# Bidirectional attention, linear projection and a top-1 routed expert feed-forward layer

A Trainium2 kernel in raw Bass, and a series of changes to it. Each change is traced through the code, then its result is given.

Rows are handled in `T` turns and context columns in `NG` pieces of at most 1024; `router_operand` fills half of `x2T` from one 512-column bank, which makes `H` 4 and `T` 8, and the pieces run from 0 to 6. In each turn the tensor engine forms scores, the vector engine copies them to `S` and finds row maxima, the scalar engine takes exponentials into `Pf`, and each piece is split into a high and a low half-precision part in `Phl` or `Ptail`. The sync queue transposes these parts by DMA, and the tensor engine accumulates the weighted context. After the turn loop the attended rows are transposed in four groups (`TURNS`), copied into `aT`, multiplied by `cT` into `caT`, projected, normalised, routed, scattered by expert and run through the expert layers. Counting semaphores order all of this across the queues, so each wait names the number of increments it needs.

## The inputs

The reference program's inputs, by name, type and shape:

~~~text
x: float32 [1, 1024, 128]
ctx_1024: float32 [1, 6404, 128]
L0_xattn_w_cq: float32 [128]
L0_xattn_b_cq: float32 []
L0_xattn_w_c: float32 [128]
L0_xattn_b_c: float32 []
L0_xattn_w_q: float32 [128]
L0_xattn_b_q: float32 []
L0_xattn_W_l: float32 [128, 512]
L0_xattn_b_l: float32 [128]
L0_ffn_wr: float32 [128, 8]
L0_ffn_br: float32 [8]
L0_ffn_w1: float32 [8, 128, 512]
L0_ffn_b1: float32 [8, 512]
L0_ffn_w2: float32 [8, 512, 128]
L0_ffn_b2: float32 [8, 128]
~~~

## The kernel

This version passes the check below. Parts that the changes do not touch are left out, as marked.

~~~python
import concourse.bass as bass
from concourse import mybir
from contextlib import ExitStack
import math
F32 = mybir.dt.float32
F16 = mybir.dt.float16
I32 = mybir.dt.int32
ACT = mybir.ActivationFunctionType
ALU = mybir.AluOpType
AX = mybir.AxisListType
P = 128
def build(nc, x, ctxT, ctx, w_cq, w_c, w_q, b3, wlT, b_l, wr, br, w1, b1, w2, b2, out):
    N, D = x.shape
    Q = ctx.shape[0]
    E, _, F = w1.shape
    T = N // P
    QT = -(-Q // P)
    QF = Q // P
    QTAIL = Q - QF * P
    QP = QT * P
    FC = F // P
    CH = 512
    NCH = -(-Q // CH)
    GR = 2 * CH
    NG = -(-Q // GR)
    TW = GR // P
    TAILP = QP - (NG - 1) * GR
    GS = 16.0
    LIFT = 14 * math.log(2.0)
    EPS = 1e-5
    NB = T + E - 1
    ROUTE_CONSTS = 17
    ROW = 2 * D + 1
    NOWHERE = 1 << 20
    RING = 3
    XRE = E * F + (F + D) + (F + D) // 2
    LAG = 4
    def cols(k, size):
        return k * size, min((k + 1) * size, Q)
    def tiles(e):
        return range(e * TW, min((e + 1) * TW, QT))
    es = ExitStack()
    with es:
        def sb(name, shape, dt=F32):
            return es.enter_context(nc.sbuf_tensor(name, shape, dt))
        def sem(name):
            return es.enter_context(nc.semaphore(name))
# ... lines 48 to 53 left out
        w2p = sb("w2p", [P, 2, E * F], F16)
        qTh = sb("qTh", [P, Q], F16)
        qTl = sb("qTl", [P, Q], F16)
        qn = sb("qn", [P, QT, 2, D], F16)
        S = sb("S", [P, Q])
# ... lines 59 to 61 left out
        PT = sb("PT", [P, 2 * QT, P], F16)
# ... lines 63 to 94 left out
        wrs = sb("wrs", [P, E])
        brs = sb("brs", [P, E])
        stageN = PT[:, :, :].rearrange("p j c -> p (j c)").bitcast(F32)
        x_re = stageT[:, XRE:XRE + N].rearrange("p (t d) -> p t d", d=D)
        b12 = stageT[:, XRE + N:XRE + N + (F + D) // 2].bitcast(F16)
        pick = stageT[:, E * F:E * F + E * P // 2].bitcast(F16).rearrange("p (e w) -> p e w", w=P)
        before = sb("before", [P, P], F16)
        ones16 = sb("ones16", [P, P], F16)
        iota_e = sb("iota_e", [P, E])
        ints = sb("ints", [P, NB * E], I32)
        kedge = sb("kedge", [P, E, T])
        slot_no = sb("slot_no", [P, NB, E])
        tri = sb("tri", [P, E, E])
        token = sb("token", [P, T], I32)
        ids = sb("ids", [P, RING], I32)
        aT, caT = qTh[:, 0:2 * N].bitcast(F32), qTh[:, 2 * N:4 * N].bitcast(F32)
        pay = qTl[:, 0:2 * T * ROW].bitcast(F32).rearrange("p (t w) -> p t w", w=ROW)
        at = [0]
        def carve(n, dt=F32):
            at[0] += n
            return S[:, at[0] - n:at[0]].bitcast(dt) if dt != F32 else S[:, at[0] - n:at[0]]
        xblk = carve(RING * D).rearrange("p (r d) -> p r d", d=D)
        rest = carve(NB * (D + 1)).rearrange("p (b w) -> p b w", w=D + 1)
        hf = carve(RING * F).rearrange("p (r f) -> p r f", f=F)
        more = carve(E * T).rearrange("p (a b) -> p a b", b=T)
        rank = carve(T * E).rearrange("p (a b) -> p a b", b=E)
        rsc = carve(T * E).rearrange("p (a b) -> p a b", b=E)
        cand = carve(T * E).rearrange("p (a b) -> p a b", b=E)
        past = carve(NB * E).rearrange("p (a b) -> p a b", b=E)
        oneh = carve(T * E // 2, F16).rearrange("p (a b) -> p a b", b=E)
        nblk, sblk, eblk = carve(E), carve(E), carve(E)
        posf, rmx, bexpf = carve(T), carve(T), carve(NB)
        pos, bexp = carve(T, I32), carve(NB, I32)
        empty = Phl[:, 2, :, :].rearrange("p a w -> p (a w)").bitcast(F32)[:, 0:ROW]
        Pc = Phl[:, :, :, :].rearrange("p r a w -> p (r a w)")
        hp = Pc[:, 0:RING * 2 * F].rearrange("p (r a f) -> p r a f", r=RING, a=2)
        xTp = Pc[:, RING * 2 * F:RING * 2 * F + RING * 2 * P].rearrange("p (r a w) -> p r a w", r=RING, a=2)
        x2n = pay[:, :, 0:D]
        x1 = pay[:, :, D:2 * D]
        x2T = Pf[:, 0, 0:N]
        yf = stageT[:, 0:RING * D].rearrange("p (r d) -> p r d", d=D)
# ... lines 136 to 139 left out
        psS = [es.enter_context(nc.psum_tensor(f"psS{i}", [P, GR], F32)) for i in range(3)]
        psX = es.enter_context(nc.psum_tensor("psX", [P, CH], F32))
        psT = [psS[2][:, 0:CH], psS[2][:, CH:GR], psX]
        psO = es.enter_context(nc.psum_tensor("psO", [P, CH], F32))
# ... lines 144 to 153 left out
        w1_landed = sem("w1_landed")
        w2_landed = sem("w2_landed")
        out_landed = sem("out_landed")
        consts_ready = sem("consts_ready")
# ... lines 158 to 223 left out
        xs = nc.dram_tensor("rows_by_expert", [NB * P, ROW], F32).ap()
# ... lines 225 to 228 left out
        H = T // 2
        GROUPS = ((0, H), (H, T - 1), (T - 1, T))
        TURNS = ((0, H), (H, T - 2), (T - 2, T - 1), (T - 1, T))
        aT_psum = [psS[2][:, 0:CH], psS[2][:, CH:GR], psS[2][:, CH:GR], psO[:, 0:P]]
        z_psum = [psS[0][:, 0:CH], psS[1][:, 0:CH], psO[:, P:P + D]]
        x2T_psum = [psS[2][:, 0:CH], psS[2][:, CH:GR]]
        router_psum = psS[0][:, CH:CH + T * E]
        rank_psum, count_psum = psS[0][:, 0:T * E], psS[1][:, 0:E]
        POOL_LOW = (3, 5)
        DVE_LOW = [n for n in range(NG) if n not in POOL_LOW]
        def ctx_rows(n):
            j0, j1 = n * 8, min(n * 8 + 8, QT)
            return stageN[:, j0 * D:j1 * D].rearrange("p (j d) -> p j d", d=D), j0, j1
        LOW_POOL = (3,)
        LOW_DVE = [e for e in range(NG) if e not in LOW_POOL]
        def wait_low(eng, t, e):
            if isinstance(t, int) and t == T - 1:
                eng.wait_ge(low_done, t * len(LOW_DVE) + e + 1)
            elif e in LOW_POOL:
                eng.wait_ge(low_pool_done, t * len(LOW_POOL) + LOW_POOL.index(e) + 1)
            else:
                eng.wait_ge(low_done, t * len(LOW_DVE) + LOW_DVE.index(e) + 1)
        def piece(e):
            n, w = len(tiles(e)), cols(e, GR)[1] - e * GR
            buf = Phl[:, e % 3, :, :] if e < NG - 1 else Ptail[:, :, :]
            return (buf.rearrange("p a w -> p (a w)"), buf[:, 0, 0:w], buf[:, 1, 0:w],
                    PT[:, 2 * e * TW:2 * e * TW + 2 * n, :])
        @block.sync
        def _(sp):
            sp.dma_start(x_sb[:, :, :], x.rearrange("(t p) d -> p t d", p=P)).then_inc(x_landed, 16)
            for n in range(NG):
                a, b = cols(n, GR)
                sp.dma_start(stageT[:, a:b], ctxT[:, a:b]).then_inc(qT_landed[n], 16)
            for n in range(NG):
# ... lines 263 to 269 left out
            sp.dma_start(xs.rearrange("(k p) w -> p k w", p=P),
                         empty[:, :].unsqueeze(1).broadcast_to([P, NB, ROW])).then_inc(slots_emptied, 16)
            sp.wait_ge(qTl_ready, len(DVE_LOW))
            sp.wait_ge(qTl_pool_ready, len(POOL_LOW))
            sp.dma_start(stageT[:, 0:E * F].rearrange("p (e f) -> p e f", f=F),
                         w1.rearrange("e h f -> h e f")).then_inc(w1_landed, 16)
# ... lines 276 to 279 left out
            def transpose(t, e, has_prev):
                wait_low(sp, t, e)
                if has_prev:
                    sp.wait_ge(pv_done, (t - 1) * NG + e + 1)
                else:
                    sp.wait_ge(qn_ready, e + 1)
                src, _, _, dst = piece(e)
                sp.dma_start_transpose(dst, src).then_inc(pT_landed[e], 16)
            for t in range(T):
                for e in range(NG):
                    transpose(t, e, t > 0)
                if t == T // 2 - 1:
                    sp.wait_ge(w_low, T // 2)
                    sp.dma_start(stageT[:, 0:E * F].rearrange("p (e k d) -> p e k d", k=FC, d=D),
                                 w2.rearrange("e (k p) d -> p e k d", p=P)).then_inc(w2_landed, 16)
            sp.wait_ge(rows_sent, 16 * T)
            for i in range(RING):
                sp.dma_start(xblk[:, i, :], xs[i * P:(i + 1) * P, 0:D]).then_inc(x_blk_landed[i], 16)
            sp.dma_start(rest[:, :, :],
                         xs.rearrange("(b p) w -> p b w", p=P)[:, :, D:ROW]).then_inc(rest_landed, 16)
            with sp.Fori(0, NB // RING - 1) as k:
                for i in range(RING):
                    sp.wait_ge(xT_in_psum, k * RING + i + 1)
                    sp.dma_start(xblk[:, i, :],
                                 xs[bass.ds((k * RING + RING + i) * P, P), 0:D]).then_inc(x_blk_landed[i], 16)
        NSMALL = 6
        NLATE = 2
        @block.gpsimd
        def _(pool):
            nc.gpsimd.memset(idf[:, :], 0.0).then_inc(consts_ready, 1)
            nc.gpsimd.memset(ones[:, :], 1.0).then_inc(consts_ready, 1)
            pool.wait_ge(consts_ready, 2)
            nc.gpsimd.affine_select(out=idf[:, :], in_=idf[:, :], compare_op=ALU.not_equal, fill=1.0, base=0,
                                    pattern=[[-1, P]], channel_multiplier=1).then_inc(consts_ready, 1)
            nc.gpsimd.memset(stageN[:, QF * D:QT * D], 0.0).then_inc(tail_zeroed, 1)
            nc.gpsimd.memset(Ptail[:, :, :], 0.0).then_inc(consts_ready, 1)
            nc.gpsimd.memset(empty[:, :], 0.0).then_inc(empty_ready, 1)
            pool.wait_ge(empty_ready, 1)
            nc.gpsimd.iota(empty[:, 2 * D:ROW].bitcast(I32), pattern=[[0, 1]], base=NOWHERE,
                           channel_multiplier=0).then_inc(empty_ready, 1)
            for n in POOL_LOW:
                a, b = cols(n, GR)
                pool.wait_ge(qTh_ready, n + 1)
                nc.gpsimd.tensor_tensor(qTl[:, a:b], stageT[:, a:b], qTh[:, a:b],
                                        ALU.subtract).then_inc(qTl_pool_ready, 1)
            for n in range(NG):
                pool.wait_ge(qnh_ready, n + 1)
                src, j0, j1 = ctx_rows(n)
                nc.gpsimd.tensor_tensor(qn[:, j0:j1, 1, :], src, qn[:, j0:j1, 0, :],
                                        ALU.subtract).then_inc(qn_ready, 1)
            step = [0]
            def then(ins):
                step[0] += 1
                ins.then_inc(route_consts, 1)
                pool.wait_ge(route_consts, step[0])
            def numbers(dst, n, pattern, base=0):
                then(nc.gpsimd.iota(ints[:, 0:n], pattern=pattern, base=base, channel_multiplier=0))
                then(nc.gpsimd.tensor_copy(dst, ints[:, 0:n]))
# ... lines 338 to 344 left out
            then(nc.gpsimd.affine_select(out=before[:, :], in_=ones16[:, :], compare_op=ALU.is_gt, fill=0.0, base=0,
                                         pattern=[[1, P]], channel_multiplier=-1))
            then(nc.gpsimd.iota(token[:, :], pattern=[[P, T]], base=0, channel_multiplier=1))
            pool.wait_ge(b12_landed, 64)
            then(nc.gpsimd.memset(b12[:, :], 0.0))
            then(nc.gpsimd.tensor_copy(b12[0:E, :], b12f[0:E, :]))
            then(nc.gpsimd.tensor_copy(b12t[32:32 + E, :], b12f[32:32 + E, :]))
            nc.gpsimd.tensor_tensor(b12[32:32 + E, :], b12f[32:32 + E, :], b12t[32:32 + E, :],
                                    ALU.subtract).then_inc(b12_ready, 1)
            pool.wait_ge(b12_ready, 1)
            then(nc.gpsimd.memset(pick[:, :, :], 0.0))
            for r in (0, 32):
                then(nc.gpsimd.affine_select(out=pick[:, :, :], in_=pick[:, :, :], compare_op=ALU.not_equal, fill=1.0,
                                             base=-r, pattern=[[-1, E], [0, P]], channel_multiplier=1))
            WC = E * F // (T // 2)
            def beside(t, first, parts, landed, last=False):
                at = (t - first) * WC
                if not last:
                    at = pool.snap(at, min_val=0, max_val=E * F - WC)
                for e in LOW_POOL if not last else ():
                    pool.wait_ge(high_done, t * NG + e + 1)
                    _, hi, lo, _ = piece(e)
                    nc.gpsimd.tensor_tensor(lo, Pf[:, e % 3, 0:hi.shape[1]], hi,
                                            ALU.subtract).then_inc(low_pool_done, 1)
                src = stageT[:, bass.ds(at, WC)]
                pool.wait_ge(landed, 16)
                nc.gpsimd.tensor_copy(parts[:, 0, bass.ds(at, WC)], src).then_inc(w_high, 1)
                pool.wait_ge(w_high, t + 1)
                nc.gpsimd.tensor_tensor(parts[:, 1, bass.ds(at, WC)], src,
                                        parts[:, 0, bass.ds(at, WC)], ALU.subtract).then_inc(w_low, 1)
            pool.wait_ge(x_re_landed, 16)
            pool.wait_ge(small_landed, 16 * NSMALL)
            nc.gpsimd.tensor_tensor(x_re, x_re, blr[:, :].unsqueeze(1).broadcast_to([P, T, D]),
                                    ALU.add).then_inc(x_re_ready, 1)
            with pool.Fori(0, T // 2) as t:
                beside(t, 0, w1p, w1_landed)
            with pool.Fori(T // 2, T - 1) as t:
                beside(t, T // 2, w2p, w2_landed)
            beside(T - 1, T // 2, w2p, w2_landed, last=True)
            pool.wait_ge(x2n_ready, T)
            nc.gpsimd.tensor_copy(pay[:, :, 2 * D:ROW].bitcast(I32), token[:, :].unsqueeze(2)).then_inc(tokens_ready, 1)
            pool.wait_ge(tokens_ready, 1)
            pool.wait_ge(slots_emptied, 16)
            pool.wait_ge(pos_ready, 1)
            for t in range(T):
                pool.indirect_dma_start(out=xs, out_offset=bass.IndirectOffsetOnAxis(ap=pos[:, t:t + 1], axis=0),
                                        in_=pay[:, t, :], in_offset=None).then_inc(rows_sent, 16)
            for b in range(NB):
                i = b % RING
                pool.wait_ge(y_ready, b + 1)
                pool.indirect_dma_start(out=out, out_offset=bass.IndirectOffsetOnAxis(ap=ids[:, i:i + 1], axis=0),
                                        in_=yf[:, i, :], in_offset=None, bounds_check=N - 1,
                                        oob_is_err=False).then_inc(y_landed[i], 16)
            for i in range(RING):
                pool.wait_ge(y_landed[i], 16 * (NB // RING))
        @block.scalar
        def _(act):
# ... lines 402 to 407 left out
            def deviation(n, t0, t1):
                act.wait_ge(var_ready, n)
                nc.scalar.activation(sc1[:, t0:t1], sc2[:, t0:t1], ACT.Sqrt).then_inc(sqrt_ready, 1)
            deviation(1, 0, T)
            for n in range(NG):
                a, b = cols(n, GR)
                act.wait_ge(qT_landed[n], 16)
                nc.scalar.copy(qTh[:, a:b], stageT[:, a:b]).then_inc(qTh_ready, 1)
            for n in range(NG):
                act.wait_ge(qn_landed[n], 16)
# ... lines 418 to 421 left out
            def exp_piece(t, e):
                a, b = cols(e, GR)
                if e == 0:
                    act.wait_ge(negb_ready, t + 1)
                if e >= 3:
                    wait_low(act, t, e - 3)
                elif not isinstance(t, int):
                    wait_low(act, t - 1, (NG - 1, 4, 5)[e])
                nc.scalar.activation(Pf[:, e % 3, 0:b - a], S[:, a:b], ACT.Exp, bias=negb[:, bass.ds(t, 1)],
                                     accum_out=Lp[:, bass.ds(t * NG + e, 1)]).then_inc(exp_done, 1)
            def high(t, e, has_prev):
                act.wait_ge(exp_done, t * NG + e + 1)
                if e == NG - 1 and has_prev:
                    act.wait_ge(pT_landed[e], 16 * t)
                elif e == NG - 1:
                    act.wait_ge(consts_ready, 4)
                elif e == 2 and not has_prev:
                    act.wait_ge(slots_emptied, 16)
                elif e >= 3:
# ... lines 441 to 445 left out
            def step(t, has_prev):
                for e in range(NG):
                    exp_piece(t, e)
                    high(t, e, has_prev)
# ... lines 450 to 464 left out
            def x_high(b, i):
                act.wait_ge(xT_in_psum, b + 1)
                if not isinstance(b, int) or b >= RING:
                    act.wait_ge(h_in_psum, b - RING + 1)
                nc.scalar.copy(xTp[:, i, 0, :], psXT[i][:, 0:P]).then_inc(xT_high, 1)
            def hidden(b, i):
                act.wait_ge(h_in_psum, b + 1)
                if not isinstance(b, int) or b >= RING:
                    act.wait_ge(h_low, b - RING + 1)
                    act.wait_ge(y_in_psum, b - RING + 1)
                nc.scalar.activation(hf[:, i, :], psH[i], ACT.Gelu).then_inc(gelu_done, 1)
                act.wait_ge(gelu_done, b + 1)
                nc.scalar.copy(hp[:, i, 0, :], hf[:, i, :]).then_inc(h_high, 1)
# ... lines 478 to 487 left out
        def _(dve):
            chain = [0]
            def link(ins):
                chain[0] += 1
                ins.then_inc(dve_chain, 1)
                dve.wait_ge(dve_chain, chain[0])
            norms = [0]
            def statistics(src, t0, t1):
                for t in range(t0, t1):
                    last = nc.vector.bn_stats(out=st[:, t, :], in_=src[:, t, :])
                link(last)
                for t in range(t0, t1):
                    last = nc.vector.bn_aggr(out=mv[:, t, :], in_=st[:, t, :])
                link(last)
            def normalise(src, dst, t0, t1, done):
                r = slice(t0, t1)
# ... lines 504 to 528 left out
            def low_qT(n):
                a, b = cols(n, GR)
                dve.wait_ge(qTh_ready, n + 1)
                nc.vector.tensor_tensor(qTl[:, a:b], stageT[:, a:b], qTh[:, a:b],
                                        ALU.subtract).then_inc(qTl_ready, 1)
            def scores(u, n, has_prev):
                a, b = cols(n, GR)
                dve.wait_ge(scores_in_psum, u * NG + n + 1)
                if has_prev:
                    dve.wait_ge(exp_done, (u - 1) * NG + n + 1)
                    if n == 0:
                        dve.wait_ge(negb_ready, u)
                nc.vector.tensor_scalar(out=S[:, a:b], in0=psS[n % 3][:, 0:b - a], scalar1=1.0 / GS, scalar2=None,
                                        op0=ALU.mult, op1=ALU.max,
                                        accum_out=mxp[:, n:n + 1]).then_inc(scores_out, 1)
            def row_max(u):
                dve.wait_ge(scores_out, (u + 1) * NG)
                nc.vector.tensor_reduce(out=mx[:, bass.ds(u, 1)], in_=mxp[:, :], axis=AX.X,
                                        op=ALU.max).then_inc(max_parts, 1)
                dve.wait_ge(max_parts, u + 1)
                nc.vector.tensor_scalar(negb[:, bass.ds(u, 1)], mx[:, bass.ds(u, 1)], -1.0, LIFT,
                                        ALU.mult, ALU.add).then_inc(negb_ready, 1)
            def low(t, e):
                if e in LOW_POOL and not (isinstance(t, int) and t == T - 1):
                    return
                dve.wait_ge(high_done, t * NG + e + 1)
                _, hi, lo, _ = piece(e)
                nc.vector.tensor_tensor(lo, Pf[:, e % 3, 0:hi.shape[1]], hi, ALU.subtract).then_inc(low_done, 1)
            def attended(t, odd):
                nc.vector.tensor_reduce(out=Ls[:, :], in_=Lp[:, bass.ds(t * NG, NG)], axis=AX.X,
                                        op=ALU.add).then_inc(o_small, 1)
                dve.wait_ge(o_small, 3 * t + 1)
                nc.vector.reciprocal(Li[:, :], Ls[:, :]).then_inc(o_small, 1)
                dve.wait_ge(o_small, 3 * t + 2)
                dve.wait_ge(pv_done, (t + 1) * NG)
                nc.vector.tensor_scalar(otmp[:, :], psA[odd][:, 0:D], Li[:, :], None, ALU.mult).then_inc(o_small, 1)
                dve.wait_ge(o_small, 3 * t + 3)
                nc.vector.scalar_tensor_tensor(out=a_sb[:, bass.ts(t, D)], in0=psA[odd][:, D:2 * D], scalar=Li[:, :],
                                               in1=otmp[:, :], op0=ALU.mult, op1=ALU.add).then_inc(o_out, 1)
            def step(t, odd, has_prev, has_next):
                for e in range(NG):
                    if e == LAG and has_prev:
                        attended(t - 1, 1 - odd)
                    if has_next:
                        scores(t + 1, e, True)
                    low(t, e)
                if has_next:
                    row_max(t + 1)
# ... lines 577 to 583 left out
            step(0, 0, False, True)
            with dve.Fori(1, T - 2, 2) as t:
                step(t, 1, True, True)
                step(t + 1, 0, True, True)
            def transposed(g):
                t0, t1 = TURNS[g]
                a, b = t0 * P, t1 * P
                dve.wait_ge(scores_in_psum, T * NG)
                dve.wait_ge(aT_in_psum, g + 1)
                link(nc.vector.tensor_copy(aT[:, a:b], aT_psum[g][:, 0:b - a]))
                nc.vector.tensor_tensor(caT[:, a:b], aT[:, a:b], cT[:, a:b], ALU.mult).then_inc(caT_ready, 1)
            def residual(g):
                dve.wait_ge(x_re_ready, 1)
                t0, t1 = GROUPS[g]
                dve.wait_ge(z_in_psum, g + 1)
                dve.wait_ge(scores_in_psum, T * NG)
                link(nc.vector.tensor_tensor(x1[:, t0:t1, :],
                                             z_psum[g][:, 0:(t1 - t0) * D].rearrange("p (t d) -> p t d", d=D),
                                             x_re[:, t0:t1, :], ALU.add))
            def router_operand(h):
                dve.wait_ge(x2T_in_psum, h + 1)
                nc.vector.tensor_copy(x2T[:, h * H * P:(h + 1) * H * P], x2T_psum[h][:, :]).then_inc(x2T_ready, 1)
            dve.wait_ge(row_term_in_psum, 1)
            link(nc.vector.tensor_tensor(Mrow[:, :], mx[:, :], psS[0][:, 0:T], ALU.add))
            nc.vector.tensor_reduce(out=m1[:, :], in_=Mrow[:, :], axis=AX.X, op=ALU.max).then_inc(m1_ready, 1)
            low(T - 1, 0)
            dve.wait_ge(m1T_in_psum, 1)
            nc.vector.tensor_reduce(out=m2[:, :], in_=psS[1][0:1, 0:P], axis=AX.X, op=ALU.max).then_inc(m2_ready, 1)
            transposed(0)
            low(T - 1, 1)
            dve.wait_ge(top_in_psum, 1)
            nc.vector.tensor_scalar(nM[:, :], psS[0][:, CH:CH + 1], -1.0, None, ALU.mult).then_inc(nM_ready, 1)
            transposed(1)
            low(T - 1, 2)
            low(T - 1, 3)
            attended(T - 2, 0)
            low(T - 1, 4)
            dve.wait_ge(q2c_in_psum, 1)
            link(nc.vector.reciprocal(Bi[:, :], psS[1][:, CH:CH + 1]))
            link(nc.vector.tensor_tensor(q2c[:, :], psS[0][:, CH:CH + 1], Bi[:, :], ALU.mult))
            dve.wait_ge(late_landed, 16 * NLATE)
            nc.vector.scalar_tensor_tensor(out=wc2[:, :], in0=wl[:, 3, :], scalar=q2c[:, :], in1=wl[:, 0, :],
                                           op0=ALU.mult, op1=ALU.add).then_inc(wc2_ready, 1)
            low(T - 1, 5)
            transposed(2)
            low(T - 1, 6)
            residual(0)
            statistics(x1, 0, H)
            normalise(x1, x2n, 0, H, x2n_ready)
            residual(1)
            statistics(x1, H, T - 1)
            attended(T - 1, 1)
            transposed(3)
            router_operand(0)
            residual(2)
            statistics(x1, T - 1, T)
            normalise(x1, x2n, H, T, x2n_ready)
            router_operand(1)
            dve.wait_ge(router_in_psum, 1)
            link(nc.vector.tensor_tensor(rsc[:, :, :], router_psum.rearrange("p (t e) -> p t e", e=E),
                                         brs[:, :].unsqueeze(1).broadcast_to([P, T, E]), ALU.add))
            link(nc.vector.tensor_reduce(out=rmx[:, :], in_=rsc[:, :, :], axis=AX.X, op=ALU.max))
            link(nc.vector.tensor_tensor(cand[:, :, :], rsc[:, :, :],
                                         rmx[:, :].unsqueeze(2).broadcast_to([P, T, E]), ALU.is_lt))
            dve.wait_ge(route_consts, ROUTE_CONSTS)
            iob = iota_e[:, :].unsqueeze(1).broadcast_to([P, T, E])
            link(nc.vector.scalar_tensor_tensor(out=cand[:, :, :], in0=cand[:, :, :], scalar=float(E), in1=iob,
                                                op0=ALU.mult, op1=ALU.add))
# ... lines 652 to 672 left out
            def x_low(b, i):
                dve.wait_ge(xT_high, b + 1)
                nc.vector.tensor_tensor(xTp[:, i, 1, :], psXT[i][:, 0:P], xTp[:, i, 0, :],
                                        ALU.subtract).then_inc(xT_low, 1)
            def hidden_low(b, i):
                dve.wait_ge(h_high, b + 1)
                nc.vector.tensor_tensor(hp[:, i, 1, :], hf[:, i, :], hp[:, i, 0, :], ALU.subtract).then_inc(h_low, 1)
            def finish(b, i):
                dve.wait_ge(y_in_psum, b + 1)
                nc.vector.tensor_tensor(yt[:, i, :], psY[i][:, 0:D], rest[:, bass.ds(b, 1), 0:D], ALU.add)\
                    .then_inc(y_part, 1)
                dve.wait_ge(y_part, b + 1)
                nc.vector.tensor_copy(ids[:, i:i + 1], rest[:, bass.ds(b, 1), D:D + 1].bitcast(I32))
                nc.vector.tensor_tensor(yf[:, i, :], psY[i][:, D:2 * D], yt[:, i, :], ALU.add).then_inc(y_ready, 1)
# ... lines 687 to 706 left out
        def _(pe):
            pe.wait_ge(consts_ready, 3)
            for t in range(T):
                pe.wait_ge(c_ready, t + 1)
                last = nc.tensor.transpose(psT[t // 4][:, (t % 4) * P:(t % 4 + 1) * P], c_sb[:, t, :], idf[:, :])
                if t % 4 == 3:
                    last.then_inc(cT_in_psum, 1)
            def scores(u, c, has_prev):
                a, b = cols(c, CH)
# ... lines 716 to 726 left out
                if c % 2 == 1 or c == NCH - 1:
                    last.then_inc(scores_in_psum, 1)
            def weighted(t, odd, e, has_prev):
                pe.wait_ge(pT_landed[e], 16 * (t + 1))
                if not has_prev:
                    pe.wait_ge(qn_ready, e + 1)
                if has_prev and e == 0 and (not isinstance(t, int) or t > 1):
                    pe.wait_ge(o_out, t - 1)
                n = len(tiles(e))
                for i, j in enumerate(tiles(e)):
                    nc.tensor.matmul(psA[odd][:, 0:2 * D], PT[:, 2 * e * TW + i, :],
                                     qn[:, j, :, :].rearrange("p a d -> p (a d)"),
                                     start=(j == 0), stop=False, skip_group_check=True)
                    last = nc.tensor.matmul(psA[odd][:, 0:D], PT[:, 2 * e * TW + n + i, :], qn[:, j, 0, :],
                                            start=False, stop=(j == QT - 1), skip_group_check=True)
                last.then_inc(pv_done, 1)
            def step(t, odd, has_prev, has_next):
                for e in range(NG):
                    if has_next:
                        for c in range(2 * e, min(2 * e + 2, NCH)):
                            scores(t + 1, c, True)
                    if e >= LAG:
                        weighted(t, odd, e - LAG, has_prev)
                    elif has_prev:
                        weighted(t - 1, 1 - odd, NG - LAG + e, True)
# ... lines 752 to 760 left out
            with pe.Fori(1, T - 2, 2) as t:
                step(t, 1, True, True)
                step(t + 1, 0, True, True)
            def turn_a(g):
                t0, t1 = TURNS[g]
                pe.wait_ge(o_out, t1)
                if g == 2:
                    pe.wait_ge(caT_ready, 2)
                for t in range(t0, t1):
                    last = nc.tensor.transpose(aT_psum[g][:, (t - t0) * P:(t - t0 + 1) * P],
                                               a_sb[:, t * D:(t + 1) * D], idf[:, :])
                last.then_inc(aT_in_psum, 1)
            def linear_a(g):
                t0, t1 = TURNS[g]
                pe.wait_ge(caT_ready, g + 1)
                if g < 2:
                    pe.wait_ge(nM_ready, 1)
                pe.wait_ge(late_landed, 16 * NLATE)
                for t in range(t0, t1):
                    k = t // H if t < T - 1 else 2
                    dst = z_psum[k][:, (t - GROUPS[k][0]) * D:(t - GROUPS[k][0] + 1) * D]
                    r = slice(t * P, (t + 1) * P)
                    nc.tensor.matmul(dst, aT[:, r], wl[:, 1, :], start=(t == GROUPS[k][0]), stop=False,
                                     skip_group_check=True)
                    nc.tensor.matmul(dst, caT[:, r], wl[:, 2, :], start=False, stop=False, skip_group_check=True)
            def linear_c(g):
                t0, t1 = GROUPS[g]
                pe.wait_ge(wc2_ready, 1)
                for t in range(t0, t1):
                    last = nc.tensor.matmul(z_psum[g][:, (t - t0) * D:(t - t0 + 1) * D], cT[:, t * P:(t + 1) * P],
                                            wc2[:, :], start=False, stop=(t == t1 - 1), skip_group_check=True)
                last.then_inc(z_in_psum, 1)
            def turn_x2(h):
                pe.wait_ge(x2n_ready, (h + 1) * H)
                for t in range(h * H, (h + 1) * H):
                    last = nc.tensor.transpose(x2T_psum[h][:, (t - h * H) * P:(t - h * H + 1) * P], x2n[:, t, :],
                                               idf[:, :])
                last.then_inc(x2T_in_psum, 1)
            def router(h):
                pe.wait_ge(x2T_ready, h + 1)
                for t in range(h * H, (h + 1) * H):
                    last = nc.tensor.matmul(router_psum[:, t * E:(t + 1) * E], x2T[:, t * P:(t + 1) * P], wrs[:, :],
                                            start=True, stop=True)
                if h == 1:
                    last.then_inc(router_in_psum, 1)
            pe.wait_ge(scores_out, T * NG)
            nc.tensor.matmul(psS[0][:, 0:T], ones[0:3, :], b3r[:, :], start=True, stop=False, skip_group_check=True)
            for t in range(T):
                last = nc.tensor.matmul(psS[0][:, t:t + 1], cT[:, t * P:(t + 1) * P], vecs[:, 2:3],
                                        start=False, stop=(t == T - 1), skip_group_check=True)
            last.then_inc(row_term_in_psum, 1)
            turn_a(0)
            turn_a(1)
            pe.wait_ge(m1_ready, 1)
            nc.tensor.transpose(psS[1][0:1, 0:P], m1[:, :], idf[:, :]).then_inc(m1T_in_psum, 1)
# ... lines 816 to 825 left out
            for t in range(T):
                nc.tensor.matmul(psS[0][:, CH:CH + 1], c_sb[:, t, :], eb[:, t:t + 1], start=(t == 0), stop=(t == T - 1))
            nc.tensor.matmul(psS[1][:, CH:CH + 1], ones[:, :], es1[:, :], start=True, stop=True)\
                .then_inc(q2c_in_psum, 1)
            weighted(T - 1, 1, 0, True)
            weighted(T - 1, 1, 1, True)
            turn_a(2)
            linear_c(0)
            weighted(T - 1, 1, 2, True)
            weighted(T - 1, 1, 3, True)
            linear_a(2)
            linear_c(1)
            for e in (4, 5, 6):
                weighted(T - 1, 1, e, True)
            turn_x2(0)
            turn_a(3)
            linear_a(3)
            linear_c(2)
            router(0)
            turn_x2(1)
            router(1)
            pe.wait_ge(chosen_ready, 1)
            nc.tensor.matmul(rank_psum, before[:, :], oneh[:, :, :].rearrange("p t e -> p (t e)"),
                             start=True, stop=False, skip_group_check=True)
            for t in range(T - 1):
                nc.tensor.matmul(rank_psum[:, (t + 1) * E:T * E], ones16[:, :],
                                 oneh[:, t, :].unsqueeze(1).broadcast_to([P, T - 1 - t, E]),
                                 start=False, stop=(t == T - 2), skip_group_check=True)
            for t in range(T):
                last = nc.tensor.matmul(count_psum, ones16[:, :], oneh[:, t, :], start=(t == 0), stop=(t == T - 1))
            last.then_inc(ranks_in_psum, 1)
            def turn(lap, i):
                pe.wait_ge(x_blk_landed[i], 16 * (lap + 1))
                b = lap * RING + i
                ago = (1, 3, 2)[i]
                if not isinstance(b, int) or b >= ago:
                    pe.wait_ge(xT_low, b - ago + 1)
                nc.tensor.transpose(psXT[i][:, 0:P], xblk[:, i, :], idf[:, :]).then_inc(xT_in_psum, 1)
            expert_reg = [pe.alloc_register(f"expert{j}") for j in range(RING + 2)]
            def experts(b, n):
                pe.reg_load(expert_reg[0:n], bexp[0:1, bass.ds(b, n)])
                return [pe.snap(r, min_val=0, max_val=E - 1) for r in expert_reg[0:n]]
            def up(b, i, e, fresh):
                pe.wait_ge(xT_low, b + 1)
                if not fresh:
                    pe.wait_ge(gelu_done, b - RING + 1)
                pe.wait_ge(b12_ready, 1)
                for f in range(FC):
# ... lines 874 to 877 left out
                    nc.tensor.matmul(dst, w_l, xTp[:, i, 0, :], start=False, stop=False)
                    last = nc.tensor.matmul(dst, b12[:, f * P:(f + 1) * P],
                                            pick[:, bass.ds(e, 1), :].rearrange("p o w -> p (o w)"),
                                            start=False, stop=True)
                last.then_inc(h_in_psum, 1)
            def down(b, i, e, fresh):
                pe.wait_ge(h_low, b + 1)
                if not fresh:
                    pe.wait_ge(y_ready, b - RING + 1)
                for f in range(FC):
                    nc.tensor.matmul(psY[i].rearrange("p (a d) -> p a d", a=2), hp[:, i, 0, f * P:(f + 1) * P],
                                     w2p[:, :, bass.ds(e * F + f * P, P)],
                                     start=(f == 0), stop=False, skip_group_check=True)
                    nc.tensor.matmul(psY[i][:, 0:D], hp[:, i, 1, f * P:(f + 1) * P],
                                     w2p[:, 0, bass.ds(e * F + f * P, P)],
                                     start=False, stop=False, skip_group_check=True)
                nc.tensor.matmul(psY[i][:, 0:D], pick[:, bass.ds(e, 1), :].rearrange("p o w -> p (o w)"),
# ... lines 895 to 918 left out
def kernel(**inputs):
# ... lines 920 to 943 left out
    args = [nc.dram_tensor(k, v.shape, _mybir.dt.from_np(v.dtype), kind="ExternalInput").ap()
            for k, v in arrays.items()]
    args.append(nc.dram_tensor("out_x", arrays["in_x"].shape, _mybir.dt.float32, kind="ExternalOutput").ap())
# ... lines 947 to 950 left out
~~~

## The check

Each version is built for the chip and then run in the instruction-level simulator with its race detector on. The run must end, and the outputs must be finite and agree with the reference within bounds. A version can fail by a data race (a PSUM bank conflict among them), a semaphore race, a deadlock, NaN or inf, wrong values, a read of memory that it has not written, or a refusal by the build. The simulator fills memory that was never written with NaN and refuses most reads of bytes that still belong to an earlier tile.

## Change 1, to the kernel above

~~~diff
--- before.py
+++ after.py
@@ -242,9 +242,7 @@
         LOW_POOL = (3,)
         LOW_DVE = [e for e in range(NG) if e not in LOW_POOL]
         def wait_low(eng, t, e):
-            if isinstance(t, int) and t == T - 1:
-                eng.wait_ge(low_done, t * len(LOW_DVE) + e + 1)
-            elif e in LOW_POOL:
+            if e in LOW_POOL:
                 eng.wait_ge(low_pool_done, t * len(LOW_POOL) + LOW_POOL.index(e) + 1)
             else:
                 eng.wait_ge(low_done, t * len(LOW_DVE) + LOW_DVE.index(e) + 1)
@@ -357,11 +355,9 @@
                 then(nc.gpsimd.affine_select(out=pick[:, :, :], in_=pick[:, :, :], compare_op=ALU.not_equal, fill=1.0,
                                              base=-r, pattern=[[-1, E], [0, P]], channel_multiplier=1))
             WC = E * F // (T // 2)
-            def beside(t, first, parts, landed, last=False):
-                at = (t - first) * WC
-                if not last:
-                    at = pool.snap(at, min_val=0, max_val=E * F - WC)
-                for e in LOW_POOL if not last else ():
+            def beside(t, first, parts, landed):
+                at = pool.snap((t - first) * WC, min_val=0, max_val=E * F - WC)
+                for e in LOW_POOL:
                     pool.wait_ge(high_done, t * NG + e + 1)
                     _, hi, lo, _ = piece(e)
                     nc.gpsimd.tensor_tensor(lo, Pf[:, e % 3, 0:hi.shape[1]], hi,
@@ -378,9 +374,8 @@
                                     ALU.add).then_inc(x_re_ready, 1)
             with pool.Fori(0, T // 2) as t:
                 beside(t, 0, w1p, w1_landed)
-            with pool.Fori(T // 2, T - 1) as t:
+            with pool.Fori(T // 2, T) as t:
                 beside(t, T // 2, w2p, w2_landed)
-            beside(T - 1, T // 2, w2p, w2_landed, last=True)
             pool.wait_ge(x2n_ready, T)
             nc.gpsimd.tensor_copy(pay[:, :, 2 * D:ROW].bitcast(I32), token[:, :].unsqueeze(2)).then_inc(tokens_ready, 1)
             pool.wait_ge(tokens_ready, 1)
@@ -606,16 +601,15 @@
             dve.wait_ge(row_term_in_psum, 1)
             link(nc.vector.tensor_tensor(Mrow[:, :], mx[:, :], psS[0][:, 0:T], ALU.add))
             nc.vector.tensor_reduce(out=m1[:, :], in_=Mrow[:, :], axis=AX.X, op=ALU.max).then_inc(m1_ready, 1)
+            transposed(0)
             low(T - 1, 0)
             dve.wait_ge(m1T_in_psum, 1)
             nc.vector.tensor_reduce(out=m2[:, :], in_=psS[1][0:1, 0:P], axis=AX.X, op=ALU.max).then_inc(m2_ready, 1)
-            transposed(0)
-            low(T - 1, 1)
+            transposed(1)
             dve.wait_ge(top_in_psum, 1)
             nc.vector.tensor_scalar(nM[:, :], psS[0][:, CH:CH + 1], -1.0, None, ALU.mult).then_inc(nM_ready, 1)
-            transposed(1)
+            low(T - 1, 1)
             low(T - 1, 2)
-            low(T - 1, 3)
             attended(T - 2, 0)
             low(T - 1, 4)
             dve.wait_ge(q2c_in_psum, 1)
@@ -624,8 +618,8 @@
             dve.wait_ge(late_landed, 16 * NLATE)
             nc.vector.scalar_tensor_tensor(out=wc2[:, :], in0=wl[:, 3, :], scalar=q2c[:, :], in1=wl[:, 0, :],
                                            op0=ALU.mult, op1=ALU.add).then_inc(wc2_ready, 1)
+            transposed(2)
             low(T - 1, 5)
-            transposed(2)
             low(T - 1, 6)
             residual(0)
             statistics(x1, 0, H)
~~~

Piece 3 of the last turn moves from the vector engine to Pool, `wait_low` loses its last-turn case, and three `transposed` calls move earlier. Two things are to be checked: whether the `low_done` and `low_pool_done` thresholds for turn `T - 1` match the increments in the order issued, and whether each moved `transposed` call waits only for tensor-engine work that needs no later vector instruction.

`low_done` gains six increments in each of turns 0 to 6, 42 in all. The last turn then calls `low` for pieces 0, 1, 2, 4, 5, 6 in that order, giving 43 to 48. `wait_low` asks `t * len(LOW_DVE) + LOW_DVE.index(e) + 1`: 43, 44, 45 for pieces 0 to 2 and 46, 47, 48 for pieces 4 to 6. Piece 3 asks `low_pool_done` for 8, and Pool's loops over turns 0 to 3 and 4 to 7 give eight. With `low(T - 1, 3)` no longer called, Pool is its only writer, and each threshold means its own piece.

`turn_a(0)` and `turn_a(1)` wait for `o_out` 4 and 6. The vector loop's last step is turn 6, which contains `attended(5)`, the sixth. The tensor engine issues both ahead of its `m1_ready` wait, so `transposed(0)` and `transposed(1)` need nothing later.

`turn_a(2)` needs `o_out` 7 from `attended(T - 2, 0)` and `caT_ready` 2. `weighted` for pieces 0 and 1, just ahead, needs `low_done` 43 and 44. All these are issued before `transposed(2)`; `low(T - 1, 5)` is not needed.

Verdict: it passes the check.

Result: the version passed the check.

## Change 2, on top of change 1

~~~diff
--- before.py
+++ after.py
@@ -544,7 +544,7 @@
                 nc.vector.tensor_scalar(negb[:, bass.ds(u, 1)], mx[:, bass.ds(u, 1)], -1.0, LIFT,
                                         ALU.mult, ALU.add).then_inc(negb_ready, 1)
             def low(t, e):
-                if e in LOW_POOL and not (isinstance(t, int) and t == T - 1):
+                if e in LOW_POOL:
                     return
                 dve.wait_ge(high_done, t * NG + e + 1)
                 _, hi, lo, _ = piece(e)
@@ -832,7 +832,7 @@
             for e in (4, 5, 6):
                 weighted(T - 1, 1, e, True)
             turn_x2(0)
-            turn_a(3)
+            turn_a(2)
             linear_a(3)
             linear_c(2)
             router(0)
~~~

The last-turn exception leaves the guard in `low`, and the tensor engine's `turn_a(3)` becomes a second `turn_a(2)`. Two things are to be checked: whether `low_done` still receives every increment that `wait_low` counts for turn `T - 1`, and whether `psO[:, 0:P]` holds the transpose of tile `T - 1` of `a_sb` when `transposed(3)` copies it.

The version it starts from calls `low(T - 1, e)` for e = 0, 1, 2, 4, 5, 6 only, so the new guard drops no instruction. `low_done` climbs from 42 to 48, and `wait_low` asks for 43 to 48. Piece 3 is counted on `low_pool_done`, which Pool brings to 8. This place holds.

`turn_a(2)` transposes row tile 6 of `a_sb` into `aT_psum[2]`, which is `psS[2][:, CH:GR]`. The second call writes the same tile there again. `linear_a(2)`, ahead of it, has waited for `caT_ready` 3, so the copy in `transposed(2)` is over and nothing collides.

The calls 0, 1, 2, 2 still bring `aT_in_psum` to 4. `transposed(3)` passes its wait and copies `aT_psum[3]`, `psO[:, 0:P]`, which received row tile 7 through `turn_a(3)`, the call now gone. `aT[:, 896:1024]` takes whatever that slice held before, `caT` their product with `cT`, and `linear_a(3)` sends both into `z_psum[2]`. `residual(2)` adds that for rows 896 to 1023. Every wait is met, and those rows carry wrong values.

Verdict: it gives wrong values.

Result: the version gave wrong values.

~~~text
output 0 (1, 1024, 128): relative error 4.755e+05 (under 2e-2 is asked for); farthest at (0, 972, 84): 12775952.0 for 0.5954013466835022
~~~

## Change 3, to the kernel above

~~~diff
--- before.py
+++ after.py
@@ -625,7 +625,6 @@
             nc.vector.scalar_tensor_tensor(out=wc2[:, :], in0=wl[:, 3, :], scalar=q2c[:, :], in1=wl[:, 0, :],
                                            op0=ALU.mult, op1=ALU.add).then_inc(wc2_ready, 1)
             low(T - 1, 5)
-            transposed(2)
             low(T - 1, 6)
             residual(0)
             statistics(x1, 0, H)
@@ -633,7 +632,7 @@
             residual(1)
             statistics(x1, H, T - 1)
             attended(T - 1, 1)
-            transposed(3)
+            transposed(2)
             router_operand(0)
             residual(2)
             statistics(x1, T - 1, T)
~~~

The call of `transposed(2)` after `low(T - 1, 5)` is removed, and the later `transposed(3)` becomes `transposed(2)`. Two things are to be checked: whether the `z_in_psum` count that `residual(1)` waits for can be reached before `transposed(2)` runs, and whether `linear_a(3)` gets its `caT_ready` count with the columns of tile `T - 1` written in `aT` and `caT`.

`residual(1)` waits for `z_in_psum` 2, and that second increment is made by `linear_c(1)`. On the tensor engine `linear_a(2)` stands directly ahead of `linear_c(1)`, and it executes `pe.wait_ge(caT_ready, g + 1)` with `g` = 2, so it needs 3. When the vector engine reaches `residual(1)`, it has issued `transposed(0)` and `transposed(1)`, so `caT_ready` stands at 2.

The third increment would come from `transposed(2)`, now issued after `residual(1)`, `statistics(x1, H, T - 1)` and `attended(T - 1, 1)`. The circle closes: the vector engine holds at `z_in_psum` 2, which needs `linear_c(1)`; the tensor engine holds ahead of it at `caT_ready` 3, which needs `transposed(2)`; that call is behind the vector engine's wait. Pool then stays at `x2n_ready` 8 and the sync queue at `rows_sent` 128.

`linear_a(3)` is a second fault. It needs `caT_ready` 4, while only three calls remain, and the columns of row tile 7 are no longer written. It is never reached, because the tensor engine stops earlier, at `linear_a(2)`.

Verdict: it deadlocks.

Result: the version deadlocked.

~~~text
DeadlockException: Deadlock detected!
simulate(): machine quiescent with 16 timeline(s) still parked — deadlock:
  core 0 I-1249: parked on SemWait { wait: SyncWait { sync_type: semaphore, id: 164, ant_name: Some("z_in_psum"), wait_mode: sem_ge_imm, wait_value: Some(2), wait_reg: None }, receive_overhead_ns: 11 }
  core 0 I-2209: parked on SemWait { wait: SyncWait { sync_type: semaphore, id: 163, ant_name: Some("caT_ready"), wait_mode: sem_ge_imm, wait_value: Some(3), wait_reg: None }, receive_overhead_ns: 12 }
  core 0 I-251: parked on SemWait { wait: SyncWait { sync_type: semaphore, id: 182, ant_name: Some("rows_sent"), wait_mode: sem_ge_imm, wait_value: Some(128), wait_reg: None }, receive_overhead_ns: 0 }
[cut]
~~~

## Change 4, on top of change 1

~~~diff
--- before.py
+++ after.py
@@ -544,7 +544,7 @@
                 nc.vector.tensor_scalar(negb[:, bass.ds(u, 1)], mx[:, bass.ds(u, 1)], -1.0, LIFT,
                                         ALU.mult, ALU.add).then_inc(negb_ready, 1)
             def low(t, e):
-                if e in LOW_POOL and not (isinstance(t, int) and t == T - 1):
+                if e in LOW_POOL:
                     return
                 dve.wait_ge(high_done, t * NG + e + 1)
                 _, hi, lo, _ = piece(e)
@@ -605,11 +605,13 @@
             low(T - 1, 0)
             dve.wait_ge(m1T_in_psum, 1)
             nc.vector.tensor_reduce(out=m2[:, :], in_=psS[1][0:1, 0:P], axis=AX.X, op=ALU.max).then_inc(m2_ready, 1)
-            transposed(1)
+            transposed(0)
+            low(T - 1, 1)
             dve.wait_ge(top_in_psum, 1)
             nc.vector.tensor_scalar(nM[:, :], psS[0][:, CH:CH + 1], -1.0, None, ALU.mult).then_inc(nM_ready, 1)
-            low(T - 1, 1)
+            transposed(1)
             low(T - 1, 2)
+            low(T - 1, 3)
             attended(T - 2, 0)
             low(T - 1, 4)
             dve.wait_ge(q2c_in_psum, 1)
@@ -832,7 +834,7 @@
             for e in (4, 5, 6):
                 weighted(T - 1, 1, e, True)
             turn_x2(0)
-            turn_a(3)
+            turn_a(2)
             linear_a(3)
             linear_c(2)
             router(0)
~~~

The guard in `low` loses its last-turn exception, a second `transposed(0)` takes the place of `transposed(1)`, which moves after `nM`, a `low(T - 1, 3)` call returns, and `turn_a(3)` becomes `turn_a(2)`. Two things are to be checked: whether each `caT_ready` threshold still implies its own group is written, and whether `psO[:, 0:P]` holds the transpose of tile `T - 1` when `transposed(3)` reads it.

The vector queue now runs `transposed` for groups 0, 0, 1, 2, 3. `linear_a(2)` waits for `caT_ready` 3, which `transposed(1)` supplies, while the columns of row tile 6 are written by `transposed(2)`, issued behind `wc2`. `linear_a(3)` waits for 4, supplied by `transposed(2)`. Both thresholds stand for the wrong group.

The fourth `aT_in_psum` increment comes from the second `turn_a(2)`, which writes row tile 6 into `psS[2][:, CH:GR]`. `transposed(3)` would copy `psO[:, 0:P]` without the transpose of tile `T - 1`. These two faults lie late in the tail.

An earlier one stands between the two `transposed(0)` calls. The first call's multiply reads `aT[:, 0:512]`, in `qTh`, and increments `caT_ready`; `link` covers only the copy before it. The second call's copy overwrites those columns after `low(T - 1, 0)` and the `m2` reduction, whose waits name `high_done` and `m1T_in_psum`. Its own name `scores_in_psum` and `aT_in_psum`. None of these waits covers the multiply, so read and overwrite race, before `transposed(1)` is issued.

Verdict: it fails with a data race.

Result: the version failed with a data race.

~~~text
RaceCondition: Single-core race (core 0)
WRITE(qTh) without proper synchronization with prior op READ(qTh) which is DVE instruction #187, but this WRITE is only synchronized with DVE instructions through #186.
Prior Instruction I-1173 : DVE TensorTensor wait:S[dve_chain]>=14 out=[dt.float32@qTh_set+1024:[[3202, 128], [1, 512]]] in=[dt.float32@qTh_set:[[3202, 128], [1, 512]], dt.float32@cT_set:[[1024, 128], [1, 512]]] op=AluOpType.mult  update:S[caT_ready]++1
Current Instruction I-1180 : DVE TensorCopy wait:S[aT_in_psum]>=1 out=[dt.float32@qTh_set:[[3202, 128], [1, 512]]] in=[dt.float32@psS2_set:[[1024, 128], [1, 512]]]  update:S[dve_chain]++1
~~~
